# A change to a kernel

A Trainium2 kernel in raw Bass. Each change is traced through the code before it is run; then its result is given, and at the end why.

## The kernel

This version passes the check below. Parts that the changes do not touch are left out, as marked.

~~~python
from contextlib import ExitStack
import concourse.bass as bass
from concourse import mybir
ALU = mybir.AluOpType
ACT = mybir.ActivationFunctionType
F32 = mybir.dt.float32
I32 = mybir.dt.int32
AX_X, AX_XY = mybir.AxisListType.X, mybir.AxisListType.XY
P = 128
B, L, D = 4, 1024, 256
TOK = B * L
H, DH = 16, 16
F = 1024
E, HD = 8, 1024
EPS_FLOW, EPS_LN = 1e-6, 1e-5
KT = D // P
T = 512
NC = T // P
G = TOK // T
GPB = L // T
NT = TOK // P
FT = F // P
HPT = P // DH
ROW = D + 4
SLOTS = NT + E - 1
FE = HD // P
UNDER_FFN = 3
NO_TOKEN = 1 << 20
class Event:
    def __init__(self, sem, per):
        self.sem, self.per = sem, per
    def wait(self, eng, g, k):
        value = g * self.per + k
        if not isinstance(value, int) or value > 0:
            eng.wait_ge(self.sem, value)
EVENTS = {
# ... lines 37 to 41 left out
    "hg": NC, "h1": NC, "h1b": NC,
    "h1t": 2, "h1tc": 2, "w1": FT, "gelu": FT, "w2": FT, "r2": NC, "bs2": NC, "ba2": NC, "ve2": NC, "rs2": NC,
    "n2": NC, "lg2": NC, "l2": NC, "r3": NC, "bs3": NC, "ba3": NC, "ve3": NC, "rs3": NC, "xn": NC, "xr": NC,
    "xrt": NC, "xrtc": NC, "lgm": NC, "lg": NC,
}
SCHEDULE = [
    ("a_proj", 0), ("b_turn", 0), ("b_ffn", 0), ("a_dots1", 0), ("b_ffn", 1), ("a_share1", 0), ("b_ffn", 2),
    ("b_ffn", 3), ("a_dots2", 0), ("b_ffn", 4), ("a_comp", 0), ("a_share2", 0), ("b_ffn", 5), ("a_pairs", 0),
    ("b_ffn", 6), ("a_mix", 0), ("b_ffn", 7), ("a_pairs", 1), ("b_ffn", 8), ("b_tail", 0), ("a_mix", 1),
    ("b_tail", 1), ("a_pairs", 2), ("b_route", 0), ("b_tail", 2), ("a_mix", 2), ("b_logit", 0), ("b_route", 1),
    ("b_tail", 3), ("a_pairs", 3), ("b_logit", 1), ("b_route", 2), ("b_tail", 4), ("a_mix", 3), ("b_logit", 2),
    ("b_route", 3), ("b_logit", 3),
]
def all_groups(eng, steps):
    def beside(ga, half, gb):
        for name, i in SCHEDULE:
            if name in steps:
                if name[0] == "a" and ga is not None:
                    steps[name](ga, half, i)
                if name[0] == "b" and gb is not None:
                    steps[name](gb, 1 - half, i)
    beside(0, 0, None)
    beside(1, 1, 0)
    with eng.Fori(1, G // 2) as i:
        beside(i * 2, 0, i * 2 - 1)
        beside(i * 2 + 1, 1, i * 2)
    beside(None, 0, G - 1)
def build(nc, x_d, xT_d, wqkvo_d, bq_d, bk_d, bv_d, bo_d, g1_d, be1_d, w1_d, b1_d, w2_d, b2_d, g2_d, be2_d,
          rw_d, fc_d, pj_d, out_d):
    ctx = ExitStack()
    with ctx:
        def sb(name, shape, dt=F32, stack=ctx):
            return stack.enter_context(nc.sbuf_tensor(name, shape, dt))
        def sem(name):
            return ctx.enter_context(nc.semaphore(name))
        ident = sb("ident", [P, P])
        upto = sb("upto", [P, P])
        before = sb("before", [P, P])
        ones = sb("ones", [P, P])
        xr = sb("xr", [P, NT, ROW])
        logits = sb("logits", [P, NT, E])
        minus_half = sb("minus_half", [P, 1])
        early, early_i = sb("early", [P, E]), sb("early_i", [P, E], I32)
        tile_at, tile_at_i = sb("tile_at", [P, SLOTS]), sb("tile_at_i", [P, SLOTS], I32)
        part1 = ExitStack()
        def s1(name, shape, dt=F32):
            return sb(name, shape, dt, part1)
        w1 = s1("w1s", [P, KT, F])
        w2 = s1("w2s", [P, FT, D])
        rw = s1("rw", [P, KT, E])
# ... lines 92 to 95 left out
        h1b = s1("h1b", [P, 2, NC, D])
        h1T = s1("h1T", [P, KT, T])
        hT = s1("hT", [P, 2, T])
        r2, n2, lg2, l2, r3, xn = (s1(n, [P, 2, D]) for n in ("r2", "n2", "lg2", "l2", "r3", "xn"))
# ... lines 100 to 102 left out
        xrT = s1("xrT", [P, KT, P])
        empty = s1("empty", [P, ROW])
# ... lines 105 to 116 left out
        xT = s1("xT", [P, 2, KT, T])
# ... lines 118 to 140 left out
        def s2(name, shape, dt=F32):
            return sb(name, shape, dt, part2)
        xs = s2("xs", [P, 3, ROW])
# ... lines 144 to 147 left out
        res, y = s2("res", [P, 3, D]), s2("y", [P, 3, D])
        mst, mmv = s2("mst", [P, 3, 6]), s2("mmv", [P, 3, 2])
        mvare, mrstd = s2("mvare", [P, 3, 1]), s2("mrstd", [P, 3, 1])
        best, first = s2("best", [P, NT]), s2("first", [P, NT])
        hit, key, onehot = (s2(n, [P, NT, E]) for n in ("hit", "key", "onehot"))
        total, upto_tile = s2("total", [P, NT, E]), s2("upto_tile", [P, NT, E])
        count_i, filled = s2("count_i", [P, E], I32), s2("filled", [P, E])
        end, begin_at = s2("end", [P, E]), s2("begin_at", [P, E])
        place = s2("place", [P, NT, E])
        place_own, slot_f = s2("place_own", [P, NT, E]), s2("slot_f", [P, NT])
        slot = s2("slot", [P, NT], I32)
        passed, expert_f = s2("passed", [P, SLOTS, E]), s2("expert_f", [P, SLOTS])
        expert = s2("expert", [P, SLOTS], I32)
        fc = s2("fc", [P, 3, KT, HD])
        pj = s2("pj", [P, E, FE, D])
        part2.close()
        bank = [ctx.enter_context(nc.psum_tensor(f"bank{n}", [P, 512], F32)) for n in range(8)]
        pa, ps0, ps1, pm, pc, pb, po0, po1 = bank
        SUMS, CARRY = 0, 128
        BANK4 = [pa, ps0, ps1, pm]
        PAIR4 = [ps0, ps1, pa, pc]
        xs_d = nc.dram_tensor("routed_rows", [SLOTS * P, ROW], F32, kind="Internal").ap()
        ev = {name: Event(sem(name), per) for name, per in EVENTS.items()}
        S = {name: ev[name].sem for name in ev}
        weights_in, tables_in = sem("weights_in"), sem("tables_in")
        xT_in, x_in = [sem("xT_in0"), sem("xT_in1")], [sem("x_in0"), sem("x_in1")]
# ... lines 174 to 176 left out
        cleared = sem("cleared")
        experts_in = [sem(f"expert{e}_in") for e in range(E)]
        fc_in = [sem(f"fc_in{n}") for n in range(3)]
        scattered, gone = sem("scattered"), sem("gone")
        rt = sem("routing_step")
        sums_up = sem("sums_up")
        xs_in = [sem(f"xs_in{n}") for n in range(3)]
        y_out = [sem(f"y_out{n}") for n in range(3)]
        M = {name: Event(sem("m_" + name), per) for name, per in {
# ... lines 186 to 188 left out
        def apart(eng):
            eng.sem_inc(apart_sem, 1)
        def chunk(c):
            return slice(c * P, (c + 1) * P)
        def row(g, c):
            if isinstance(g, int):
                return xr[:, g * NC + c, 0:D]
            return xr[:, bass.ds(g * NC + c, 1), 0:D].rearrange("p a d -> p (a d)")
        def values(c, n):
            return vpad[:, c:c + n].rearrange("p c j (e k) -> p c (j e) k", e=2)[:, :, :, 0:DH]
        def diag(c):
            return vpad[:, c].rearrange("p j (e k) -> p j e k", e=2)[:, :, :, 0:DH]
        @block.sync
        def _(sp):
# ... lines 203 to 205 left out
            def load_xT(g, half):
                if not isinstance(g, int):
                    ev["proj"].wait(sp, g - 2, 6)
                sp.dma_start(xT[:, half], xT_d[:, :, g * T:g * T + T] if isinstance(g, int) else
                             xT_d[:, :, bass.ds(g * T, T)]).then_inc(xT_in[half], 16)
            def load_x(g, half):
                if not isinstance(g, int):
                    ev["r3"].wait(sp, g - 2, NC)
                src = x_d[:, g * NC:g * NC + NC] if isinstance(g, int) else x_d[:, bass.ds(g * NC, NC)]
                sp.dma_start(x[:, half], src).then_inc(x_in[half], 16)
# ... lines 216 to 223 left out
            sp.dma_start(rw[:], rw_d.rearrange("(k p) n -> p k n", p=P)).then_inc(tables_in, 16)
            load_xT(1, 1)
            load_x(1, 1)
            sp.wait_ge(cleared, 1)
            for a in range(3):
                n = SLOTS // 3
                sp.dma_start(xs_d.rearrange("(s p) r -> p s r", p=P)[:, a * n:a * n + n, :],
                             empty[:].unsqueeze(1).broadcast_to([P, n, ROW])).then_inc(gone, 16)
            with sp.Fori(1, G // 2) as i:
                for half in range(2):
                    load_xT(i * 2 + half, half)
                    load_x(i * 2 + half, half)
            def load_expert(e):
                sp.dma_start(pj[:, e], pj_d[e].rearrange("(k p) n -> p k n", p=P)).then_inc(experts_in[e], 16)
            ev["h1"].wait(sp, G - 1, NC)
            for e in range(UNDER_FFN, E):
                load_expert(e)
            for name in ("h1b", "l2", "xr", "lg"):
                ev[name].wait(sp, G - 1, NC)
            for e in range(UNDER_FFN):
                load_expert(e)
# ... lines 245 to 253 left out
            def load_rows(t, s):
                j = t * 3 + s
                if not isinstance(t, int):
                    M["res"].wait(sp, j - 3, 1)
                    apart(sp)
                src = xs_d[j * P:j * P + P, :] if isinstance(j, int) else xs_d[bass.ds(j * P, P), :]
                sp.dma_start(xs[:, s], src).then_inc(xs_in[s], 16)
            sp.wait_ge(rt, R_DONE)
            for s in range(3):
                load_up(0, s)
            sp.wait_ge(scattered, 16 * NT)
            for s in range(3):
                load_rows(0, s)
            with sp.Fori(1, SLOTS // 3) as t:
# ... lines 268 to 273 left out
        def _(pe):
            pe.wait_ge(weights_in, 16 * 4)
            pe.wait_ge(masks_done, 1)
            pe.wait_ge(vector_ready, TABLES)
            wq, wk, wv, wo = (wqkvo[:, n] for n in range(4))
            def project(g, half, _):
                pe.wait_ge(xT_in[half], (g - half) * 8 + 16)
                for n, w in enumerate((wq, wq, wk, wk)):
                    m = n % 2
                    if n == 0:
                        ev["r1"].wait(pe, g - 1, NC)
                    if n == 1:
                        ev["sttmp"].wait(pe, g - 1, NC)
                    if n == 2:
                        ev["sm"].wait(pe, g - 1, 4 * NC)
                    if n == 3:
                        ev["xatc"].wait(pe, g - 1, NC)
                    for k in range(KT):
                        last = nc.tensor.matmul(BANK4[n][:], w[:, k, chunk(m)], xT[:, half, k, :],
                                                start=(k == 0), stop=(k == KT - 1))
                    last.then_inc(S["proj"], 1)
                for n in range(2):
                    ev["sig"].wait(pe, g, n + 1)
                    for c in range(2):
                        for k in range(KT):
                            last = nc.tensor.matmul(BANK4[n][:, c * D:c * D + D], xT[:, half, k, chunk(2 * n + c)],
                                                    wv[:, k, :], start=(k == 0), stop=(k == KT - 1))
                    last.then_inc(S["proj"], 1)
            def dots(g, ready, done):
                ev[ready].wait(pe, g, 2)
                for c in range(NC):
# ... lines 305 to 314 left out
            def dots1(g, half, _):
                dots(g, "dot1", "hs1")
# ... lines 317 to 399 left out
            def ffn(g, half, f):
# ... lines 401 to 409 left out
                if f > 0:
                    ev["gelu"].wait(pe, g, f)
                    if f == 1:
                        ev["r2"].wait(pe, g - 1, NC)
                        ev["lg"].wait(pe, g - 1, NC)
                    for c in range(NC):
                        last = nc.tensor.matmul((po0, po1)[c // 2][:, (c % 2) * D:(c % 2) * D + D],
                                                hT[:, (f - 1) % 2, chunk(c)], w2[:, f - 1, :],
# ... lines 418 to 428 left out
            def logit(g, half, c):
                ev["xrtc"].wait(pe, g, c + 1)
                ev["r2"].wait(pe, g, 2)
                ev["lg"].wait(pe, g, c)
                for m in range(KT):
                    last = nc.tensor.matmul(po0[:, 0:E], xrT[:, m, :],
                                            rw[:, m, :], start=(m == 0), stop=(m == KT - 1))
                last.then_inc(S["lgm"], 1)
            pe.wait_ge(tables_in, 16 * 10)
            all_groups(pe, {"a_proj": project, "a_dots1": dots1, "a_share1": share1, "a_dots2": dots2,
                            "a_comp": comp_carry, "a_share2": share2, "a_pairs": pairs, "a_mix": mix,
                            "b_turn": turn, "b_ffn": ffn, "b_route": route, "b_logit": logit})
            pe.wait_ge(rt, R_ONEHOT)
            flat = onehot[:].rearrange("p t e -> p (t e)")
            nc.tensor.matmul(pa[:, 0:NT * E], before[:], flat, start=True, stop=True)
            nc.tensor.matmul(ps0[:, 0:NT * E], ones[:], flat, start=True, stop=True).then_inc(sums_up, 1)
            h_bank, x_bank, o_bank = (ps0, ps1), pa, pb
            def turn_rows(t, s):
                j = t * 3 + s
                pe.wait_ge(xs_in[s], t * 16 + 16)
                M["xsT"].wait(pe, j - 1, 1)
                for m in range(KT):
                    last = nc.tensor.transpose(x_bank[:, chunk(m)], xs[:, s, chunk(m)], ident[:])
                last.then_inc(M["turned"].sem, 1)
# ... lines 453 to 471 left out
                    last = nc.tensor.matmul(o_bank[:, 0:D], actT[:, s, f, :], pj[:, bass.ds(own, 1), f, :].rearrange("p a n -> p (a n)"),
                                            start=(f == 0), stop=(f == FE - 1))
                last.then_inc(M["down"].sem, 1)
            pe.wait_ge(rt, R_DONE)
            for e in range(E):
                pe.wait_ge(experts_in[e], 16)
            turn_rows(0, 0)
# ... lines 479 to 496 left out
        def _(act):
            act.wait_ge(weights_in, 16 * 4)
            act.wait_ge(tables_in, 16 * 10)
            def squash(g, half, _):
                for n in range(4):
                    ev["proj"].wait(act, g, n + 1)
                    dst, bias, m = (qT, bq, n) if n < 2 else (kT, bk, n - 2)
                    nc.scalar.activation(dst[:, m, :], BANK4[n][:], ACT.Sigmoid, bias=bias[:, m:m + 1])\
                        .then_inc(S["sig"], 1)
# ... lines 506 to 540 left out
                    .then_inc(S["gelu"], 1)
            def take_row(g, half, c):
                ev["xn"].wait(act, g, c + 1)
                nc.scalar.activation(row(g, c), xn[:, c % 2], ACT.Copy).then_inc(S["xr"], 1)
                ev["xrt"].wait(act, g, c + 1)
                ev["lgm"].wait(act, g, c)
                nc.scalar.activation(xrT[:].rearrange("p a b -> p (a b)"), pb[:, 0:D], ACT.Copy)\
                    .then_inc(S["xrtc"], 1)
            all_groups(act, {"a_proj": squash, "a_dots2": exps,
                             "a_share2": split_q, "a_pairs": take_k, "a_mix": take_x, "b_turn": take_h, "b_ffn": gelu,
                             "b_route": take_row})
# ... lines 552 to 569 left out
        def _(pool):
            made = [0]
            def make(ins):
                made[0] += 1
                ins.then_inc(masks, 1)
                pool.wait_ge(masks, made[0])
# ... lines 576 to 613 left out
            make(nc.gpsimd.memset(total_ex[:], 0.0))
            make(nc.gpsimd.iota(early_i[:], [[1, E]], base=-E, channel_multiplier=0))
            make(nc.gpsimd.tensor_copy(early[:], early_i[:]))
            make(nc.gpsimd.iota(tile_at_i[:], [[P, SLOTS]], base=0, channel_multiplier=0))
            make(nc.gpsimd.tensor_copy(tile_at[:], tile_at_i[:]))
            make(nc.gpsimd.memset(vpad[:], 0.0))
            pool.sem_inc(masks_done, 1)
            make(nc.gpsimd.iota(xr[:].bitcast(I32)[:, :, D:ROW], [[P, NT], [0, ROW - D]], base=0,
                                channel_multiplier=1))
            make(nc.gpsimd.memset(empty[:, 0:D], 0.0))
            make(nc.gpsimd.memset(empty[:].bitcast(I32)[:, D:ROW], NO_TOKEN))
            pool.sem_inc(cleared, 1)
            pool.wait_ge(tables_in, 16 * 10)
            def add_bo(g, half, _):
                pool.wait_ge(x_in[half], (g - half) * 8 + 16)
                ev["r1"].wait(pool, g - 1, NC)
                nc.gpsimd.tensor_tensor(xb[:], x[:, half], bo[:].unsqueeze(1).broadcast_to([P, NC, D]), ALU.add)\
                    .then_inc(S["xb"], 1)
# ... lines 632 to 643 left out
                nc.gpsimd.tensor_tensor(h1b[:, half, c], h1[:, half, c], b2[:], ALU.add).then_inc(S["h1b"], 1)
# ... lines 645 to 656 left out
                nc.gpsimd.tensor_tensor(l2[:, c % 2], lg2[:, c % 2], be2[:], ALU.add).then_inc(S["l2"], 1)
# ... lines 658 to 661 left out
                    apart(pool)
                    nc.gpsimd.tensor_scalar(qm[:, 1, m], cc[:, 0, m], parity[:, 1:2], None, ALU.mult)\
                        .then_inc(S["qm1"], 1)
            all_groups(pool, {"a_proj": add_bo, "a_share2": split_q, "a_mix": norm1, "b_tail": norm2})
            pool.wait_ge(rt, R_DONE)
            pool.wait_ge(gone, 16 * 3)
            for t in range(NT):
                nc.gpsimd.indirect_dma_start(
                    out=xs_d, out_offset=bass.IndirectOffsetOnAxis(ap=slot[:, t:t + 1], axis=0),
                    in_=xr[:, t, :], in_offset=None).then_inc(scattered, 16)
            def store(t, s):
                M["vare"].wait(pool, t * 3 + s, 1)
                nc.gpsimd.tensor_tensor(mrstd[:, s], mvare[:, s], minus_half[:], ALU.pow).then_inc(M["rstd"].sem, 1)
                M["y"].wait(pool, t * 3 + s, 1)
# ... lines 676 to 683 left out
        def _(dve):
            dve.wait_ge(masks_done, 1)
            made = [0]
            def make(ins):
                made[0] += 1
                ins.then_inc(vector_ready, 1)
                dve.wait_ge(vector_ready, made[0])
# ... lines 691 to 712 left out
            def dot(w, other, done):
                flat = cc[:, w].rearrange("p m t -> p (m t)")
                nc.vector.scalar_tensor_tensor(flat, other[:].rearrange("p m t -> p (m t)"), EPS_FLOW, flat,
                                               ALU.add, ALU.mult).then_inc(S[done], 1)
            def begin(g, half, _):
                ev["sig"].wait(dve, g, 4)
                ev["upd"].wait(dve, g - 1, NC)
                for w in range(2):
                    for m in range(KT):
                        scan(cc[:, w, m], (kT, qT)[w][:, m], EPS_FLOW if half == 0 else
                             carry1[:, 2 * w + m:2 * w + m + 1], "scan1")
                ev["scan1"].wait(dve, g, 4)
                nc.vector.tensor_copy(carry1[:].unsqueeze(2), cc[:, :, :, T - 1:T].rearrange("p w m t -> p (w m) t"))\
                    .then_inc(S["carry1"], 1)
                ev["carry1"].wait(dve, g, 1)
                dot(0, qT, "dot1")
                dot(1, kT, "dot1")
                for n in range(2):
                    ev["proj"].wait(dve, g, 5 + n)
                    nc.vector.tensor_tensor(values(2 * n, 2), BANK4[n][:].rearrange("p (c h d) -> p c h d", c=2, d=DH),
                                            bv[:].rearrange("p (h d) -> p h d", d=DH).unsqueeze(1).broadcast_to(
                                                [P, 2, H, DH]), ALU.add).then_inc(S["v"], 1)
# ... lines 735 to 821 left out
            def tail(g, half, c):
# ... lines 823 to 830 left out
                if c > 0:
# ... lines 832 to 836 left out
                    ev["xr"].wait(dve, g, d - 1)
                    ev["xrt"].wait(dve, g, d - 1)
                    norm(g, d + 1, 2, r3[:, d % 2], xn[:, d % 2], d, "xn")
            def take_logits(g, half, c):
                ev["lgm"].wait(dve, g, c + 1)
                at = logits[:, g * NC + c, :] if isinstance(g, int) else logits[:, bass.ds(g * NC + c, 1), :]\
                    .rearrange("p a e -> p (a e)")
                nc.vector.tensor_copy(at, po0[:, 0:E])\
                    .then_inc(S["lg"], 1)
            all_groups(dve, {"a_proj": begin, "a_dots1": share1, "a_share1": scaled, "a_dots2": conserve,
                             "a_comp": scale_q, "a_share2": scaled_q, "a_pairs": pairs, "a_mix": mix,
                             "b_tail": tail, "b_logit": take_logits})
            steps = [0]
            def step(ins):
                steps[0] += 1
                ins.then_inc(rt, 1)
                dve.wait_ge(rt, steps[0])
            def over_e(tile):
                return tile[:].unsqueeze(2).broadcast_to([P, NT, E])
            def over_t(tile):
                return tile[:].unsqueeze(1).broadcast_to([P, NT, E])
            ev["lg"].wait(dve, G - 1, NC)
            ev["lgm"].wait(dve, G - 1, NC)
            step(nc.vector.tensor_reduce(best[:], logits[:], AX_X, ALU.max))
            step(nc.vector.tensor_tensor(hit[:], logits[:], over_e(best), ALU.is_equal))
            step(nc.vector.tensor_tensor(key[:], hit[:], over_t(early), ALU.mult))
            step(nc.vector.tensor_reduce(first[:], key[:], AX_X, ALU.min))
            step(nc.vector.tensor_tensor(onehot[:], over_t(early), over_e(first), ALU.is_equal))
            assert steps[0] == R_ONEHOT
            dve.wait_ge(sums_up, 1)
            step(nc.vector.tensor_copy(total[:].rearrange("p t e -> p (t e)"), ps0[:, 0:NT * E]))
            for e in range(E):
                step(nc.vector.tensor_tensor_scan(upto_tile[:, :, e], ones[:, 0:NT], total[:, :, e], 0.0,
                                                  ALU.mult, ALU.add))
            step(nc.vector.tensor_scalar(count_i[:], upto_tile[:, NT - 1, :], float(P - 1), None, ALU.add))
            step(nc.vector.tensor_scalar(count_i[:], count_i[:], 7, 7, ALU.arith_shift_right,
                                         ALU.logical_shift_left))
            step(nc.vector.tensor_copy(filled[:], count_i[:]))
            step(nc.vector.tensor_tensor_scan(end[:], ones[:, 0:E], filled[:], 0.0, ALU.mult, ALU.add))
            step(nc.vector.tensor_tensor(begin_at[:], end[:], filled[:], ALU.subtract))
            step(nc.vector.tensor_tensor(place[:], upto_tile[:], total[:], ALU.subtract))
            step(nc.vector.tensor_tensor(place[:], place[:], over_t(begin_at), ALU.add))
            step(nc.vector.tensor_tensor(place[:], pa[:, 0:NT * E].rearrange("p (t e) -> p t e", e=E), place[:],
                                         ALU.add))
            step(nc.vector.tensor_tensor(place_own[:], place[:], onehot[:], ALU.mult))
            step(nc.vector.tensor_reduce(slot_f[:], place_own[:], AX_X, ALU.add))
            step(nc.vector.tensor_copy(slot[:], slot_f[:]))
            step(nc.vector.tensor_tensor(passed[:], tile_at[:].unsqueeze(2).broadcast_to([P, SLOTS, E]),
                                         end[:].unsqueeze(1).broadcast_to([P, SLOTS, E]), ALU.is_ge))
            step(nc.vector.tensor_reduce(expert_f[:], passed[:], AX_X, ALU.add))
            step(nc.vector.tensor_scalar(expert[:], expert_f[:], float(E - 1), None, ALU.min))
            assert steps[0] == R_DONE
            def square(t, s):
                j = t * 3 + s
                for n, src in enumerate((ps0, ps1)):
                    M["relu"].wait(dve, j, n + 1)
                    M["down"].wait(dve, j - 3, 1)
                    nc.vector.tensor_tensor(actT[:, s, 4 * n:4 * n + 4, :].rearrange("p f t -> p (f t)"), src[:],
                                            relu[:, n], ALU.mult).then_inc(M["act"].sem, 1)
            def finish(t, s):
                j = t * 3 + s
                M["down"].wait(dve, j, 1)
                dve.wait_ge(xs_in[s], t * 16 + 16)
                if not isinstance(t, int) or t > 0:
                    dve.wait_ge(y_out[s], t * 16)
                    apart(dve)
                nc.vector.tensor_copy(token[:, s:s + 1], xs[:, s, D:D + 1].bitcast(I32)).then_inc(M["token"].sem, 1)
                nc.vector.tensor_tensor(res[:, s], pb[:, 0:D], xs[:, s, 0:D], ALU.add).then_inc(M["res"].sem, 1)
                M["res"].wait(dve, j, 1)
                nc.vector.bn_stats(mst[:, s], res[:, s]).then_inc(M["stats"].sem, 1)
                M["stats"].wait(dve, j, 1)
                apart(dve)
                nc.vector.bn_aggr(mmv[:, s], mst[:, s]).then_inc(M["aggr"].sem, 1)
                M["aggr"].wait(dve, j, 1)
                nc.vector.tensor_scalar(mvare[:, s], mmv[:, s, 1:2], EPS_LN, None, ALU.add)\
                    .then_inc(M["vare"].sem, 1)
                M["rstd"].wait(dve, j, 1)
                nc.vector.tensor_scalar(y[:, s], res[:, s], mmv[:, s, 0:1], mrstd[:, s], ALU.subtract, ALU.mult)\
                    .then_inc(M["y"].sem, 1)
# ... lines 916 to 924 left out
                    finish(t, s)
            finish(SLOTS // 3 - 1, 2)
TABLES = 3 + 4 + 1 + 2 * 5
R_ONEHOT = 5
R_DONE = R_ONEHOT + 1 + E + 11 + 3
_INS = ["x", "xT", "wqkvo", "bq", "bk", "bv", "bo", "g1", "be1", "w1", "b1", "w2", "b2", "g2", "be2", "rw", "fc", "pj"]
def kernel(**inputs):
    import numpy as np
# ... lines 933 to 936 left out
    def columns(vector):
        return vector.reshape(-1, P).T
# ... lines 939 to 952 left out
    args = [nc.dram_tensor(n, arrays[n].shape, mybir.dt.from_np(arrays[n].dtype), kind="ExternalInput").ap()
            for n in arrays]
    out = nc.dram_tensor("out_rows", [TOK, D], F32, kind="ExternalOutput").ap()
# ... lines 956 to 959 left out
~~~

## The check

Each version is built for the chip and then run in the instruction-level simulator with its race detector on. The run must end, and the outputs must be finite and agree with the reference within bounds. A version can fail by a data race, a semaphore race, a deadlock, NaN or inf, wrong values, a read of memory that it has not written, or a refusal by the build. The simulator fills memory that was never written with NaN and refuses most reads of bytes that still belong to an earlier tile.

## Change 1, to the kernel above

~~~diff
--- before.py
+++ after.py
@@ -26,6 +26,7 @@
 FE = HD // P
 UNDER_FFN = 3
 NO_TOKEN = 1 << 20
+BEFORE_ANY = 2 * NC * 16
 class Event:
     def __init__(self, sem, per):
         self.sem, self.per = sem, per
@@ -42,30 +43,32 @@
     "hg": NC, "h1": NC, "h1b": NC,
     "h1t": 2, "h1tc": 2, "w1": FT, "gelu": FT, "w2": FT, "r2": NC, "bs2": NC, "ba2": NC, "ve2": NC, "rs2": NC,
     "n2": NC, "lg2": NC, "l2": NC, "r3": NC, "bs3": NC, "ba3": NC, "ve3": NC, "rs3": NC, "xn": NC, "xr": NC,
-    "xrt": NC, "xrtc": NC, "lgm": NC, "lg": NC,
+    "xrt": NC, "xrtc": NC, "lgm": NC, "choose": 5, "count": 1, "place": 3, "acc": 1, "slot": 1, "scattered": 16 * NC,
 }
 SCHEDULE = [
-    ("a_proj", 0), ("b_turn", 0), ("b_ffn", 0), ("a_dots1", 0), ("b_ffn", 1), ("a_share1", 0), ("b_ffn", 2),
+    ("a_proj", 0), ("c_count", 0), ("a_proj", 1), ("a_proj", 2), ("a_proj", 3), ("a_proj", 4), ("a_proj", 5),
+    ("b_turn", 0), ("b_ffn", 0), ("a_dots1", 0), ("b_ffn", 1), ("a_share1", 0), ("b_ffn", 2),
     ("b_ffn", 3), ("a_dots2", 0), ("b_ffn", 4), ("a_comp", 0), ("a_share2", 0), ("b_ffn", 5), ("a_pairs", 0),
     ("b_ffn", 6), ("a_mix", 0), ("b_ffn", 7), ("a_pairs", 1), ("b_ffn", 8), ("b_tail", 0), ("a_mix", 1),
     ("b_tail", 1), ("a_pairs", 2), ("b_route", 0), ("b_tail", 2), ("a_mix", 2), ("b_logit", 0), ("b_route", 1),
     ("b_tail", 3), ("a_pairs", 3), ("b_logit", 1), ("b_route", 2), ("b_tail", 4), ("a_mix", 3), ("b_logit", 2),
-    ("b_route", 3), ("b_logit", 3),
+    ("b_route", 3), ("b_logit", 3), ("b_choose", 0),
 ]
+LAG = {"a": 0, "b": 1, "c": 2}
 def all_groups(eng, steps):
-    def beside(ga, half, gb):
+    def period(n, half):
         for name, i in SCHEDULE:
             if name in steps:
-                if name[0] == "a" and ga is not None:
-                    steps[name](ga, half, i)
-                if name[0] == "b" and gb is not None:
-                    steps[name](gb, 1 - half, i)
-    beside(0, 0, None)
-    beside(1, 1, 0)
+                g = n - LAG[name[0]]
+                if not isinstance(n, int) or 0 <= g < G:
+                    steps[name](g, half ^ (LAG[name[0]] & 1), i)
+    period(0, 0)
+    period(1, 1)
     with eng.Fori(1, G // 2) as i:
-        beside(i * 2, 0, i * 2 - 1)
-        beside(i * 2 + 1, 1, i * 2)
-    beside(None, 0, G - 1)
+        period(i * 2, 0)
+        period(i * 2 + 1, 1)
+    period(G, 0)
+    period(G + 1, 1)
 def build(nc, x_d, xT_d, wqkvo_d, bq_d, bk_d, bv_d, bo_d, g1_d, be1_d, w1_d, b1_d, w2_d, b2_d, g2_d, be2_d,
           rw_d, fc_d, pj_d, out_d):
     ctx = ExitStack()
@@ -78,8 +81,13 @@
         upto = sb("upto", [P, P])
         before = sb("before", [P, P])
         ones = sb("ones", [P, P])
-        xr = sb("xr", [P, NT, ROW])
-        logits = sb("logits", [P, NT, E])
+        xrow = sb("xrow", [P, 2, NC, ROW])
+        best, first = sb("best", [P, NC]), sb("first", [P, NC])
+        hit, key, onehot = (sb(n, [P, NC, E]) for n in ("hit", "key", "onehot"))
+        place, place_own, slot_f = sb("place", [P, NC, E]), sb("place_own", [P, NC, E]), sb("slot_f", [P, NC])
+        slot = sb("slot", [P, 2, NC], I32)
+        acc, begin_at = sb("acc", [P, E]), sb("begin_at", [P, E])
+        begin_i = sb("begin_i", [P, E], I32)
         minus_half = sb("minus_half", [P, 1])
         early, early_i = sb("early", [P, E]), sb("early_i", [P, E], I32)
         tile_at, tile_at_i = sb("tile_at", [P, SLOTS]), sb("tile_at_i", [P, SLOTS], I32)
@@ -148,25 +156,21 @@
         res, y = s2("res", [P, 3, D]), s2("y", [P, 3, D])
         mst, mmv = s2("mst", [P, 3, 6]), s2("mmv", [P, 3, 2])
         mvare, mrstd = s2("mvare", [P, 3, 1]), s2("mrstd", [P, 3, 1])
-        best, first = s2("best", [P, NT]), s2("first", [P, NT])
-        hit, key, onehot = (s2(n, [P, NT, E]) for n in ("hit", "key", "onehot"))
-        total, upto_tile = s2("total", [P, NT, E]), s2("upto_tile", [P, NT, E])
         count_i, filled = s2("count_i", [P, E], I32), s2("filled", [P, E])
-        end, begin_at = s2("end", [P, E]), s2("begin_at", [P, E])
-        place = s2("place", [P, NT, E])
-        place_own, slot_f = s2("place_own", [P, NT, E]), s2("slot_f", [P, NT])
-        slot = s2("slot", [P, NT], I32)
+        end, unused = s2("end", [P, E]), s2("unused", [P, E])
         passed, expert_f = s2("passed", [P, SLOTS, E]), s2("expert_f", [P, SLOTS])
-        expert = s2("expert", [P, SLOTS], I32)
+        skipped, over = s2("skipped", [P, SLOTS, E]), s2("over", [P, SLOTS])
+        expert, at_tile = s2("expert", [P, SLOTS], I32), s2("at_tile", [P, SLOTS], I32)
         fc = s2("fc", [P, 3, KT, HD])
         pj = s2("pj", [P, E, FE, D])
         part2.close()
         bank = [ctx.enter_context(nc.psum_tensor(f"bank{n}", [P, 512], F32)) for n in range(8)]
         pa, ps0, ps1, pm, pc, pb, po0, po1 = bank
         SUMS, CARRY = 0, 128
+        EARLIER, TOTAL = NC * E, 2 * NC * E
         BANK4 = [pa, ps0, ps1, pm]
         PAIR4 = [ps0, ps1, pa, pc]
-        xs_d = nc.dram_tensor("routed_rows", [SLOTS * P, ROW], F32, kind="Internal").ap()
+        xs_d = nc.dram_tensor("routed_rows", [(E * NT + 1) * P, ROW], F32, kind="Internal").ap()
         ev = {name: Event(sem(name), per) for name, per in EVENTS.items()}
         S = {name: ev[name].sem for name in ev}
         weights_in, tables_in = sem("weights_in"), sem("tables_in")
@@ -177,9 +181,9 @@
         cleared = sem("cleared")
         experts_in = [sem(f"expert{e}_in") for e in range(E)]
         fc_in = [sem(f"fc_in{n}") for n in range(3)]
-        scattered, gone = sem("scattered"), sem("gone")
+        ids_next = sem("ids_next")
+        gone = sem("gone")
         rt = sem("routing_step")
-        sums_up = sem("sums_up")
         xs_in = [sem(f"xs_in{n}") for n in range(3)]
         y_out = [sem(f"y_out{n}") for n in range(3)]
         M = {name: Event(sem("m_" + name), per) for name, per in {
@@ -190,10 +194,8 @@
             eng.sem_inc(apart_sem, 1)
         def chunk(c):
             return slice(c * P, (c + 1) * P)
-        def row(g, c):
-            if isinstance(g, int):
-                return xr[:, g * NC + c, 0:D]
-            return xr[:, bass.ds(g * NC + c, 1), 0:D].rearrange("p a d -> p (a d)")
+        def wait_scattered(eng, g):
+            eng.wait_ge(S["scattered"], BEFORE_ANY + (g - 1) * NC * 16)
         def values(c, n):
             return vpad[:, c:c + n].rearrange("p c j (e k) -> p c (j e) k", e=2)[:, :, :, 0:DH]
         def diag(c):
@@ -224,21 +226,28 @@
             sp.dma_start(rw[:], rw_d.rearrange("(k p) n -> p k n", p=P)).then_inc(tables_in, 16)
             load_xT(1, 1)
             load_x(1, 1)
+            tiles_d = xs_d.rearrange("(s p) r -> p s r", p=P)
+            def empty_tiles(g):
+                for e in range(E):
+                    at = e * NT + g * NC
+                    dst = tiles_d[:, at:at + NC, :] if isinstance(g, int) else tiles_d[:, bass.ds(at, NC), :]
+                    sp.dma_start(dst, empty[:].unsqueeze(1).broadcast_to([P, NC, ROW])).then_inc(gone, 16)
             sp.wait_ge(cleared, 1)
-            for a in range(3):
-                n = SLOTS // 3
-                sp.dma_start(xs_d.rearrange("(s p) r -> p s r", p=P)[:, a * n:a * n + n, :],
-                             empty[:].unsqueeze(1).broadcast_to([P, n, ROW])).then_inc(gone, 16)
+            sp.dma_start(tiles_d[:, E * NT:E * NT + 1, :], empty[:].unsqueeze(1).broadcast_to([P, 1, ROW]))\
+                .then_inc(gone, 16)
+            for g in range(2):
+                empty_tiles(g)
             with sp.Fori(1, G // 2) as i:
                 for half in range(2):
                     load_xT(i * 2 + half, half)
                     load_x(i * 2 + half, half)
+                    empty_tiles(i * 2 + half)
             def load_expert(e):
                 sp.dma_start(pj[:, e], pj_d[e].rearrange("(k p) n -> p k n", p=P)).then_inc(experts_in[e], 16)
             ev["h1"].wait(sp, G - 1, NC)
             for e in range(UNDER_FFN, E):
                 load_expert(e)
-            for name in ("h1b", "l2", "xr", "lg"):
+            for name in ("h1b", "l2", "xr", "lgm"):
                 ev[name].wait(sp, G - 1, NC)
             for e in range(UNDER_FFN):
                 load_expert(e)
@@ -256,12 +265,14 @@
                 if not isinstance(t, int):
                     M["res"].wait(sp, j - 3, 1)
                     apart(sp)
-                src = xs_d[j * P:j * P + P, :] if isinstance(j, int) else xs_d[bass.ds(j * P, P), :]
-                sp.dma_start(xs[:, s], src).then_inc(xs_in[s], 16)
-            sp.wait_ge(rt, R_DONE)
+                at = at_tile[0:1, j:j + 1] if isinstance(j, int) else at_tile[0:1, bass.ds(j, 1)]
+                n = sp.value_load(at, min_val=0, max_val=E * NT)
+                sp.dma_start(xs[:, s], tiles_d[:, bass.ds(n, 1), :].rearrange("p a r -> p (a r)")).then_inc(xs_in[s], 16)
+            sp.wait_ge(rt, R_EXPERT)
             for s in range(3):
                 load_up(0, s)
-            sp.wait_ge(scattered, 16 * NT)
+            sp.wait_ge(rt, R_DONE)
+            sp.wait_ge(S["scattered"], BEFORE_ANY + 16 * NT)
             for s in range(3):
                 load_rows(0, s)
             with sp.Fori(1, SLOTS // 3) as t:
@@ -276,10 +287,11 @@
             pe.wait_ge(masks_done, 1)
             pe.wait_ge(vector_ready, TABLES)
             wq, wk, wv, wo = (wqkvo[:, n] for n in range(4))
-            def project(g, half, _):
-                pe.wait_ge(xT_in[half], (g - half) * 8 + 16)
-                for n, w in enumerate((wq, wq, wk, wk)):
-                    m = n % 2
+            def project(g, half, n):
+                if n == 0:
+                    pe.wait_ge(xT_in[half], (g - half) * 8 + 16)
+                if n < 4:
+                    w, m = (wq, wq, wk, wk)[n], n % 2
                     if n == 0:
                         ev["r1"].wait(pe, g - 1, NC)
                     if n == 1:
@@ -291,14 +303,14 @@
                     for k in range(KT):
                         last = nc.tensor.matmul(BANK4[n][:], w[:, k, chunk(m)], xT[:, half, k, :],
                                                 start=(k == 0), stop=(k == KT - 1))
-                    last.then_inc(S["proj"], 1)
-                for n in range(2):
-                    ev["sig"].wait(pe, g, n + 1)
+                else:
+                    ev["sig"].wait(pe, g, n - 3)
                     for c in range(2):
                         for k in range(KT):
-                            last = nc.tensor.matmul(BANK4[n][:, c * D:c * D + D], xT[:, half, k, chunk(2 * n + c)],
+                            last = nc.tensor.matmul(BANK4[n - 4][:, c * D:c * D + D],
+                                                    xT[:, half, k, chunk(2 * (n - 4) + c)],
                                                     wv[:, k, :], start=(k == 0), stop=(k == KT - 1))
-                    last.then_inc(S["proj"], 1)
+                last.then_inc(S["proj"], 1)
             def dots(g, ready, done):
                 ev[ready].wait(pe, g, 2)
                 for c in range(NC):
@@ -411,7 +423,7 @@
                     ev["gelu"].wait(pe, g, f)
                     if f == 1:
                         ev["r2"].wait(pe, g - 1, NC)
-                        ev["lg"].wait(pe, g - 1, NC)
+                        ev["acc"].wait(pe, g - 1, 1)
                     for c in range(NC):
                         last = nc.tensor.matmul((po0, po1)[c // 2][:, (c % 2) * D:(c % 2) * D + D],
                                                 hT[:, (f - 1) % 2, chunk(c)], w2[:, f - 1, :],
@@ -429,19 +441,26 @@
             def logit(g, half, c):
                 ev["xrtc"].wait(pe, g, c + 1)
                 ev["r2"].wait(pe, g, 2)
-                ev["lg"].wait(pe, g, c)
-                for m in range(KT):
-                    last = nc.tensor.matmul(po0[:, 0:E], xrT[:, m, :],
-                                            rw[:, m, :], start=(m == 0), stop=(m == KT - 1))
+                for m in range(KT):
+                    last = nc.tensor.matmul(po0[:, c * E:c * E + E], xrT[:, m, :],
+                                            rw[:, m, :], start=(m == 0), stop=(m == KT - 1), skip_group_check=True)
                 last.then_inc(S["lgm"], 1)
+            def count(g, half, _):
+                ev["choose"].wait(pe, g, 5)
+                own = onehot[:].rearrange("p c e -> p (c e)")
+                nc.tensor.matmul(po0[:, EARLIER:EARLIER + NC * E], before[:], own, start=True, stop=False,
+                                 skip_group_check=True)
+                for d in range(1, NC):
+                    nc.tensor.matmul(po0[:, EARLIER + d * E:EARLIER + NC * E], ones[:], own[:, 0:(NC - d) * E],
+                                     start=False, stop=(d == NC - 1), skip_group_check=True)
+                for c in range(NC):
+                    last = nc.tensor.matmul(po0[:, TOTAL:TOTAL + E], ones[:], own[:, c * E:c * E + E],
+                                            start=(c == 0), stop=(c == NC - 1), skip_group_check=True)
+                last.then_inc(S["count"], 1)
             pe.wait_ge(tables_in, 16 * 10)
             all_groups(pe, {"a_proj": project, "a_dots1": dots1, "a_share1": share1, "a_dots2": dots2,
                             "a_comp": comp_carry, "a_share2": share2, "a_pairs": pairs, "a_mix": mix,
-                            "b_turn": turn, "b_ffn": ffn, "b_route": route, "b_logit": logit})
-            pe.wait_ge(rt, R_ONEHOT)
-            flat = onehot[:].rearrange("p t e -> p (t e)")
-            nc.tensor.matmul(pa[:, 0:NT * E], before[:], flat, start=True, stop=True)
-            nc.tensor.matmul(ps0[:, 0:NT * E], ones[:], flat, start=True, stop=True).then_inc(sums_up, 1)
+                            "b_turn": turn, "b_ffn": ffn, "b_route": route, "b_logit": logit, "c_count": count})
             h_bank, x_bank, o_bank = (ps0, ps1), pa, pb
             def turn_rows(t, s):
                 j = t * 3 + s
@@ -472,7 +491,7 @@
                     last = nc.tensor.matmul(o_bank[:, 0:D], actT[:, s, f, :], pj[:, bass.ds(own, 1), f, :].rearrange("p a n -> p (a n)"),
                                             start=(f == 0), stop=(f == FE - 1))
                 last.then_inc(M["down"].sem, 1)
-            pe.wait_ge(rt, R_DONE)
+            pe.wait_ge(rt, R_EXPERT)
             for e in range(E):
                 pe.wait_ge(experts_in[e], 16)
             turn_rows(0, 0)
@@ -497,8 +516,8 @@
         def _(act):
             act.wait_ge(weights_in, 16 * 4)
             act.wait_ge(tables_in, 16 * 10)
-            def squash(g, half, _):
-                for n in range(4):
+            def squash(g, half, n):
+                if n < 4:
                     ev["proj"].wait(act, g, n + 1)
                     dst, bias, m = (qT, bq, n) if n < 2 else (kT, bk, n - 2)
                     nc.scalar.activation(dst[:, m, :], BANK4[n][:], ACT.Sigmoid, bias=bias[:, m:m + 1])\
@@ -541,7 +560,9 @@
                     .then_inc(S["gelu"], 1)
             def take_row(g, half, c):
                 ev["xn"].wait(act, g, c + 1)
-                nc.scalar.activation(row(g, c), xn[:, c % 2], ACT.Copy).then_inc(S["xr"], 1)
+                if c == 0:
+                    wait_scattered(act, g)
+                nc.scalar.activation(xrow[:, half, c, 0:D], xn[:, c % 2], ACT.Copy).then_inc(S["xr"], 1)
                 ev["xrt"].wait(act, g, c + 1)
                 ev["lgm"].wait(act, g, c)
                 nc.scalar.activation(xrT[:].rearrange("p a b -> p (a b)"), pb[:, 0:D], ACT.Copy)\
@@ -614,17 +635,23 @@
             make(nc.gpsimd.memset(total_ex[:], 0.0))
             make(nc.gpsimd.iota(early_i[:], [[1, E]], base=-E, channel_multiplier=0))
             make(nc.gpsimd.tensor_copy(early[:], early_i[:]))
-            make(nc.gpsimd.iota(tile_at_i[:], [[P, SLOTS]], base=0, channel_multiplier=0))
+            make(nc.gpsimd.iota(begin_i[:], [[NT * P, E]], base=0, channel_multiplier=0))
+            make(nc.gpsimd.tensor_copy(begin_at[:], begin_i[:]))
+            make(nc.gpsimd.tensor_copy(acc[:], begin_i[:]))
+            make(nc.gpsimd.iota(tile_at_i[:], [[1, SLOTS]], base=0, channel_multiplier=0))
             make(nc.gpsimd.tensor_copy(tile_at[:], tile_at_i[:]))
             make(nc.gpsimd.memset(vpad[:], 0.0))
             pool.sem_inc(masks_done, 1)
-            make(nc.gpsimd.iota(xr[:].bitcast(I32)[:, :, D:ROW], [[P, NT], [0, ROW - D]], base=0,
-                                channel_multiplier=1))
+            ids = xrow[:].rearrange("p a c r -> p (a c) r").bitcast(I32)[:, :, D:ROW]
+            make(nc.gpsimd.iota(ids, [[P, 2 * NC], [0, ROW - D]], base=-L, channel_multiplier=1))
             make(nc.gpsimd.memset(empty[:, 0:D], 0.0))
             make(nc.gpsimd.memset(empty[:].bitcast(I32)[:, D:ROW], NO_TOKEN))
             pool.sem_inc(cleared, 1)
+            pool.sem_inc(S["scattered"], BEFORE_ANY)
             pool.wait_ge(tables_in, 16 * 10)
-            def add_bo(g, half, _):
+            def add_bo(g, half, n):
+                if n > 0:
+                    return
                 pool.wait_ge(x_in[half], (g - half) * 8 + 16)
                 ev["r1"].wait(pool, g - 1, NC)
                 nc.gpsimd.tensor_tensor(xb[:], x[:, half], bo[:].unsqueeze(1).broadcast_to([P, NC, D]), ALU.add)\
@@ -662,13 +689,21 @@
                     apart(pool)
                     nc.gpsimd.tensor_scalar(qm[:, 1, m], cc[:, 0, m], parity[:, 1:2], None, ALU.mult)\
                         .then_inc(S["qm1"], 1)
-            all_groups(pool, {"a_proj": add_bo, "a_share2": split_q, "a_mix": norm1, "b_tail": norm2})
-            pool.wait_ge(rt, R_DONE)
-            pool.wait_ge(gone, 16 * 3)
-            for t in range(NT):
-                nc.gpsimd.indirect_dma_start(
-                    out=xs_d, out_offset=bass.IndirectOffsetOnAxis(ap=slot[:, t:t + 1], axis=0),
-                    in_=xr[:, t, :], in_offset=None).then_inc(scattered, 16)
+            def scatter(g, half, _):
+                wait_scattered(pool, g)
+                apart(pool)
+                mine = xrow[:, half].bitcast(I32)[:, :, D:D + 1]
+                nc.gpsimd.tensor_scalar(mine, mine, L, None, ALU.add).then_inc(ids_next, 1)
+                pool.wait_ge(ids_next, g + 1)
+                ev["xr"].wait(pool, g, NC)
+                pool.wait_ge(gone, (g + 1) * E * 16 + 16)
+                ev["slot"].wait(pool, g, 1)
+                for c in range(NC):
+                    nc.gpsimd.indirect_dma_start(
+                        out=xs_d, out_offset=bass.IndirectOffsetOnAxis(ap=slot[:, half, c:c + 1], axis=0),
+                        in_=xrow[:, half, c, :], in_offset=None).then_inc(S["scattered"], 16)
+            all_groups(pool, {"a_proj": add_bo, "a_share2": split_q, "a_mix": norm1, "b_tail": norm2,
+                              "c_count": scatter})
             def store(t, s):
                 M["vare"].wait(pool, t * 3 + s, 1)
                 nc.gpsimd.tensor_tensor(mrstd[:, s], mvare[:, s], minus_half[:], ALU.pow).then_inc(M["rstd"].sem, 1)
@@ -714,7 +749,9 @@
                 flat = cc[:, w].rearrange("p m t -> p (m t)")
                 nc.vector.scalar_tensor_tensor(flat, other[:].rearrange("p m t -> p (m t)"), EPS_FLOW, flat,
                                                ALU.add, ALU.mult).then_inc(S[done], 1)
-            def begin(g, half, _):
+            def begin(g, half, n):
+                if n < 5:
+                    return
                 ev["sig"].wait(dve, g, 4)
                 ev["upd"].wait(dve, g - 1, NC)
                 for w in range(2):
@@ -837,54 +874,60 @@
                     ev["xr"].wait(dve, g, d - 1)
                     ev["xrt"].wait(dve, g, d - 1)
                     norm(g, d + 1, 2, r3[:, d % 2], xn[:, d % 2], d, "xn")
-            def take_logits(g, half, c):
-                ev["lgm"].wait(dve, g, c + 1)
-                at = logits[:, g * NC + c, :] if isinstance(g, int) else logits[:, bass.ds(g * NC + c, 1), :]\
-                    .rearrange("p a e -> p (a e)")
-                nc.vector.tensor_copy(at, po0[:, 0:E])\
-                    .then_inc(S["lg"], 1)
+            def over_e(tile, n):
+                return tile[:].unsqueeze(2).broadcast_to([P, n, E])
+            def over_t(tile, n):
+                return tile[:].unsqueeze(1).broadcast_to([P, n, E])
+            def choose(g, half, _):
+                lg = po0[:, 0:NC * E].rearrange("p (c e) -> p c e", e=E)
+                ev["lgm"].wait(dve, g, NC)
+                nc.vector.tensor_reduce(best[:], lg, AX_X, ALU.max).then_inc(S["choose"], 1)
+                ev["choose"].wait(dve, g, 1)
+                nc.vector.tensor_tensor(hit[:], lg, over_e(best, NC), ALU.is_equal).then_inc(S["choose"], 1)
+                ev["choose"].wait(dve, g, 2)
+                nc.vector.tensor_tensor(key[:], hit[:], over_t(early, NC), ALU.mult).then_inc(S["choose"], 1)
+                ev["choose"].wait(dve, g, 3)
+                nc.vector.tensor_reduce(first[:], key[:], AX_X, ALU.min).then_inc(S["choose"], 1)
+                ev["choose"].wait(dve, g, 4)
+                nc.vector.tensor_tensor(onehot[:], over_t(early, NC), over_e(first, NC), ALU.is_equal)\
+                    .then_inc(S["choose"], 1)
+            def place_rows(g, half, _):
+                ev["count"].wait(dve, g, 1)
+                ev["acc"].wait(dve, g - 1, 1)
+                nc.vector.tensor_tensor(place[:], po0[:, EARLIER:EARLIER + NC * E].rearrange("p (c e) -> p c e", e=E),
+                                        over_t(acc, NC), ALU.add).then_inc(S["place"], 1)
+                ev["place"].wait(dve, g, 1)
+                nc.vector.tensor_tensor(place_own[:], place[:], onehot[:], ALU.mult).then_inc(S["place"], 1)
+                nc.vector.tensor_tensor(acc[:], po0[:, TOTAL:TOTAL + E], acc[:], ALU.add).then_inc(S["acc"], 1)
+                ev["place"].wait(dve, g, 2)
+                nc.vector.tensor_reduce(slot_f[:], place_own[:], AX_X, ALU.add).then_inc(S["place"], 1)
+                ev["place"].wait(dve, g, 3)
+                wait_scattered(dve, g)
+                nc.vector.tensor_copy(slot[:, half], slot_f[:]).then_inc(S["slot"], 1)
             all_groups(dve, {"a_proj": begin, "a_dots1": share1, "a_share1": scaled, "a_dots2": conserve,
                              "a_comp": scale_q, "a_share2": scaled_q, "a_pairs": pairs, "a_mix": mix,
-                             "b_tail": tail, "b_logit": take_logits})
+                             "b_tail": tail, "b_choose": choose, "c_count": place_rows})
             steps = [0]
             def step(ins):
                 steps[0] += 1
                 ins.then_inc(rt, 1)
                 dve.wait_ge(rt, steps[0])
-            def over_e(tile):
-                return tile[:].unsqueeze(2).broadcast_to([P, NT, E])
-            def over_t(tile):
-                return tile[:].unsqueeze(1).broadcast_to([P, NT, E])
-            ev["lg"].wait(dve, G - 1, NC)
-            ev["lgm"].wait(dve, G - 1, NC)
-            step(nc.vector.tensor_reduce(best[:], logits[:], AX_X, ALU.max))
-            step(nc.vector.tensor_tensor(hit[:], logits[:], over_e(best), ALU.is_equal))
-            step(nc.vector.tensor_tensor(key[:], hit[:], over_t(early), ALU.mult))
-            step(nc.vector.tensor_reduce(first[:], key[:], AX_X, ALU.min))
-            step(nc.vector.tensor_tensor(onehot[:], over_t(early), over_e(first), ALU.is_equal))
-            assert steps[0] == R_ONEHOT
-            dve.wait_ge(sums_up, 1)
-            step(nc.vector.tensor_copy(total[:].rearrange("p t e -> p (t e)"), ps0[:, 0:NT * E]))
-            for e in range(E):
-                step(nc.vector.tensor_tensor_scan(upto_tile[:, :, e], ones[:, 0:NT], total[:, :, e], 0.0,
-                                                  ALU.mult, ALU.add))
-            step(nc.vector.tensor_scalar(count_i[:], upto_tile[:, NT - 1, :], float(P - 1), None, ALU.add))
-            step(nc.vector.tensor_scalar(count_i[:], count_i[:], 7, 7, ALU.arith_shift_right,
-                                         ALU.logical_shift_left))
+            ev["acc"].wait(dve, G - 1, 1)
+            step(nc.vector.tensor_tensor(filled[:], acc[:], begin_at[:], ALU.subtract))
+            step(nc.vector.tensor_scalar(count_i[:], filled[:], float(P - 1), None, ALU.add))
+            step(nc.vector.tensor_scalar(count_i[:], count_i[:], 7, None, ALU.arith_shift_right))
             step(nc.vector.tensor_copy(filled[:], count_i[:]))
             step(nc.vector.tensor_tensor_scan(end[:], ones[:, 0:E], filled[:], 0.0, ALU.mult, ALU.add))
-            step(nc.vector.tensor_tensor(begin_at[:], end[:], filled[:], ALU.subtract))
-            step(nc.vector.tensor_tensor(place[:], upto_tile[:], total[:], ALU.subtract))
-            step(nc.vector.tensor_tensor(place[:], place[:], over_t(begin_at), ALU.add))
-            step(nc.vector.tensor_tensor(place[:], pa[:, 0:NT * E].rearrange("p (t e) -> p t e", e=E), place[:],
-                                         ALU.add))
-            step(nc.vector.tensor_tensor(place_own[:], place[:], onehot[:], ALU.mult))
-            step(nc.vector.tensor_reduce(slot_f[:], place_own[:], AX_X, ALU.add))
-            step(nc.vector.tensor_copy(slot[:], slot_f[:]))
             step(nc.vector.tensor_tensor(passed[:], tile_at[:].unsqueeze(2).broadcast_to([P, SLOTS, E]),
-                                         end[:].unsqueeze(1).broadcast_to([P, SLOTS, E]), ALU.is_ge))
+                                         over_t(end, SLOTS), ALU.is_ge))
             step(nc.vector.tensor_reduce(expert_f[:], passed[:], AX_X, ALU.add))
             step(nc.vector.tensor_scalar(expert[:], expert_f[:], float(E - 1), None, ALU.min))
+            assert steps[0] == R_EXPERT
+            step(nc.vector.tensor_scalar(unused[:], filled[:], -1.0, float(NT), ALU.mult, ALU.add))
+            step(nc.vector.tensor_tensor(skipped[:], passed[:], over_t(unused, SLOTS), ALU.mult))
+            step(nc.vector.tensor_reduce(over[:], skipped[:], AX_X, ALU.add))
+            step(nc.vector.tensor_tensor(over[:], over[:], tile_at[:], ALU.add))
+            step(nc.vector.tensor_scalar(at_tile[:], over[:], float(E * NT), None, ALU.min))
             assert steps[0] == R_DONE
             def square(t, s):
                 j = t * 3 + s
@@ -925,8 +968,8 @@
                     finish(t, s)
             finish(SLOTS // 3 - 1, 2)
 TABLES = 3 + 4 + 1 + 2 * 5
-R_ONEHOT = 5
-R_DONE = R_ONEHOT + 1 + E + 11 + 3
+R_EXPERT = 8
+R_DONE = R_EXPERT + 5
 _INS = ["x", "xT", "wqkvo", "bq", "bk", "bv", "bo", "g1", "be1", "w1", "b1", "w2", "b2", "g2", "be2", "rw", "fc", "pj"]
 def kernel(**inputs):
     import numpy as np
~~~

### Trace

1. Diff in order.
   - `BEFORE_ANY` = 2*4*16 = 128. Event `lg` goes; `choose` 5, `count`, `place` 3, `acc`, `slot` and `scattered` 64 arrive.
   - SCHEDULE splits `a_proj` into six, adds `c_count` at lag 2 and `b_choose` at the end. `period` replaces `beside`.
   - `xrow` [P,2,4,260] replaces `xr` and `logits`. Routing tiles shrink to NC and move to `ctx`; `over`, `skipped`, `at_tile` are added in part 2.
   - `routed_rows` grows to 257 tiles. `ids_next` is added; `sums_up` goes.
   - SP: `empty_tiles(g)` issues eight DMAs on `gone`. `load_rows` reads a tile number from `at_tile`.
   - PE: `project` by step, logits at columns c*E of `po0`, `count` at columns 32 to 71.
   - ACT: `squash` by step; `take_row` writes `xrow`.
   - Pool: new iotas, `sem_inc(S["scattered"], BEFORE_ANY)`, and `scatter`.
   - DVE: `choose`, `place_rows`, a shorter final chain; R_EXPERT = 8, R_DONE = 13.

2. Periods. G = 8. Period 0 has a(0); period 1 a(1), b(0); period 2 a(2), b(1), c(0). The Fori covers periods 2 to 7. Period 8 has b(7), c(6); period 9 c(7). Half for b is flipped and for c kept: c(0) in period 2 has half 0, c(7) in period 9 half 1. All match g mod 2.

3. Can the new order deadlock? In period n PE runs project 0, count(n-2), project 1 to 5. `count` needs `choose` of n-2, issued by DVE at the end of period n-1. DVE does nothing in `begin` until n = 5, so `place_rows` comes first and needs from other engines only `count` and the scatter count. Pool does `add_bo`, then `scatter`, which needs `slot` from `place_rows`. `take_row(g)` in period g+1 needs scatter(g-2), issued in period g. No cycle appears.

4. `po0`. `logit` now omits the `lg` wait, but each c writes its own 8 columns and nobody reads until `ev["lgm"].wait(dve, g, NC)`. `ev["r2"].wait(pe, g, 2)` covers the FFN reads of `po0`. `count` waits for `choose` 5, after both reads of the logits. The FFN of the next group waits for `ev["acc"].wait(pe, g - 1, 1)`; the place read finished before that through `place` 1. The DVE accesses and the PE writes of this bank are thus ordered.

5. Accumulation bits in `count`. `before` over columns 32 to 63 has start=True. The three `ones` products at 40, 48 and 56 add where bits are set. Only then does TOTAL's start=True clear the bank's bits; EARLIER takes no more matmuls, so its data stand. For chunk 3 the sum adds chunks 0, 1 and 2: d=1 gives 2, d=2 gives 1, d=3 gives 0. Correct, and 72 columns fit in 512.

6. Routing tiles reused between groups. `onehot` of g-1 is read by `count(g-1)` and `place_own(g-1)`; both finished before `choose(g)`, by `count` and `place` 2. `best`, `first`, `hit` and `key` are guarded by the five waits. `acc` is updated after place 1 completes, and the next group waits for `acc`. Start values come from `begin_i` by `make`, before `masks_done`. Clean.

7. Token ids. iota gives p + 128*n - 1024, n = 0..7. The first `+ L` on half 0 gives 0..511, on half 1 512..1023; group 2 gives 1024 upward. Pool waits for the old scatter before the add and for `ids_next` g+1 after it. Values stay below 2^24. ACT writes columns 0:D and Pool column D, so they do not overlap.

8. Final numbers. `filled` = acc - begin_at, plus 127, shifted by 7: tiles per expert. `over` = t + sum over passed of (32 - filled): for expert k, 32k plus the offset inside it. Past all experts it is at least 256, clamped to 256, the empty tile. Step counts: eight steps to `expert`, five more to `at_tile`. `load_rows` comes after `rt` R_DONE, so its `value_load` sees written bytes.

9. Space. `xr` took 33,280 bytes per partition and `xrow` takes 8,320; NT-sized tiles shrink. No pressure. Part 2 overlays part 1: DVE's first part 2 write follows `acc` of group 7, hence `lgm` of group 7; `lgm` replaces `lg` before SP loads experts 0 to 2, and covers `rw` and `xrT`. `route` and other readers are partly left out, and their lines are not judged.

10. `gone`. Increments: one DMA for the last tile, then `empty_tiles(0)` with eight and `empty_tiles(1)` with eight, issued back to back without a wait: 16, then up to 144, then up to 272. The reader is `pool.wait_ge(gone, (g + 1) * E * 16 + 16)`: 144 at g = 0, 272 at g = 1. Can only group 0's DMAs make 144? Nothing orders `empty_tiles(1)` behind the completion of `empty_tiles(0)`. The Trainium skill's DMA page says completion is not FIFO per issuing engine, and that when DMAs in flight share a semaphore, a wait for an intermediate total can pass before the earlier one has landed. The old code waited for 48 of 48, a total. Now 144 is an intermediate value and increments of group 1 can help meet it, unless another edge closes that.

11. Does some other edge close it? `empty_tiles(2)` waits for `proj` and `r3` of group 0, compute events that say nothing about `gone`. `scatter(0)` also waits `xr` and `slot`. If no other edge covers the fills, a late fill of tile e*32 could overwrite scattered rows, so a DRAM race would lie behind the same wait. In real time the fills are long done, so values would probably be right.

12. `scattered`. ACT in period 3, `take_row(2)`, waits for 128 + 64 = 192. Pool's `scatter(0)` in period 2 makes four DMAs and `scatter(1)` in period 3 four more; before the latter, `wait_scattered(pool, 1)` asks only 128, which the `sem_inc` already supplied. So groups 0 and 1 can be in flight together, and 192 can be met by increments of group 1 while a group 0 DMA still reads `xrow` half 0 or `slot`. The DVE and Pool waits of group 2 have the same form. A second instance; the initial 128 itself only offsets the counts. The final wait, 128 + 512, is a total and sound.

13. Weighing. Arithmetic, PSUM order, buffers and schedule hold. The one open fault is counting several in-flight DMAs on one semaphore with intermediate thresholds, likely met first at `gone` >= 144 and then at `scattered` >= 192. The passing code kept a semaphore per half or slot (`xT_in`, `x_in`, `xs_in`, `y_out`) or waited for totals. The forecast is a semaphore race, with the reservation that the checker may treat DMAs of one queue as finishing in order.

Verdict before the run: it fails with a semaphore race (chance of passing: 36 in 100).

### Result

The version produced NaN or inf.

~~~text
NonfiniteError: xrow has 384 nan elements, 1.153846153846154%
~~~

## Trying a fix

The message's total follows from its percentage: 384 / 0.0115384615 = 33,280 = 128 * 260, one `xrow[:, half, c, :]` as a scatter reads it. Its 384 NaN are 128 * 3, three columns on every partition. The new iota, with `base=-L`, fills all four columns `D:ROW` with p + 128n - 1024, which lies between -1024 and -1. Such an int32 has its top bits all ones, so read as F32 it is NaN. In `scatter`, `+ L` reaches only `D:D + 1`; step 7 checked that column alone, and columns D+1 to D+3 stay negative. The old iota began at 0. A repair can make all four columns nonnegative before `indirect_dma_start`. Widening the add to `D:ROW` does so for both halves and keeps the ids; no other printed iota start survives negative into an F32 DMA.

~~~diff
--- before.py
+++ after.py
@@ -693,5 +693,5 @@
                 wait_scattered(pool, g)
                 apart(pool)
-                mine = xrow[:, half].bitcast(I32)[:, :, D:D + 1]
+                mine = xrow[:, half].bitcast(I32)[:, :, D:ROW]
                 nc.gpsimd.tensor_scalar(mine, mine, L, None, ALU.add).then_inc(ids_next, 1)
                 pool.wait_ge(ids_next, g + 1)
~~~

The first add on each half yields 0 to 1023 in all four columns, later ones at most 4095: small positive bit patterns, finite as F32. ACT still writes only `0:D`, and the existing waits cover the wider write. No count or space changes. The remaining risk is steps 10 to 12: partial totals on `gone` and `scattered` may now show as a semaphore race. The stopped run had passed the first `gone` wait, which clears it only if races are reported at once. Chance of passing: 42 in 100.

The patched version stopped with an error in the simulator.

~~~text
RuntimeError: Attempt to update semaphore #177 scattered in software dma but it must start at 0 and instead its value is 128
~~~

### A second try, on top of the first

The first fault is gone: the scatter's rows are finite, and a second one that the NaN hid now shows. A semaphore that a software DMA raises must be 0 at its first such use, but `pool.sem_inc(S["scattered"], BEFORE_ANY)` puts 2 * 4 * 16 = 128 there before the first `indirect_dma_start`. The offset kept `(g - 1) * NC * 16` from going to -64 at group 0. A semaphore per half supplies that without an offset: `(g - half) * NC * 8` is 0, 0, 64, 64 for groups 0 to 3. It also cures step 12, since an uncounted scatter of one half follows every wait for the earlier one. Step 10's `gone` is split likewise, and SP waits for a half's earlier fills before issuing more.

~~~diff
--- before.py
+++ after.py
@@ -27,5 +27,4 @@
 UNDER_FFN = 3
 NO_TOKEN = 1 << 20
-BEFORE_ANY = 2 * NC * 16
 class Event:
     def __init__(self, sem, per):
@@ -44,5 +43,5 @@
     "h1t": 2, "h1tc": 2, "w1": FT, "gelu": FT, "w2": FT, "r2": NC, "bs2": NC, "ba2": NC, "ve2": NC, "rs2": NC,
     "n2": NC, "lg2": NC, "l2": NC, "r3": NC, "bs3": NC, "ba3": NC, "ve3": NC, "rs3": NC, "xn": NC, "xr": NC,
-    "xrt": NC, "xrtc": NC, "lgm": NC, "choose": 5, "count": 1, "place": 3, "acc": 1, "slot": 1, "scattered": 16 * NC,
+    "xrt": NC, "xrtc": NC, "lgm": NC, "choose": 5, "count": 1, "place": 3, "acc": 1, "slot": 1,
 }
 SCHEDULE = [
@@ -183,5 +182,6 @@
         fc_in = [sem(f"fc_in{n}") for n in range(3)]
         ids_next = sem("ids_next")
-        gone = sem("gone")
+        scattered = [Event(sem(f"scattered{n}"), 8 * NC) for n in range(2)]
+        gone = [sem("gone0"), sem("gone1")]
         rt = sem("routing_step")
         xs_in = [sem(f"xs_in{n}") for n in range(3)]
@@ -195,6 +195,6 @@
         def chunk(c):
             return slice(c * P, (c + 1) * P)
-        def wait_scattered(eng, g):
-            eng.wait_ge(S["scattered"], BEFORE_ANY + (g - 1) * NC * 16)
+        def wait_scattered(eng, g, half):
+            scattered[half].wait(eng, g - half, 0)
         def values(c, n):
             return vpad[:, c:c + n].rearrange("p c j (e k) -> p c (j e) k", e=2)[:, :, :, 0:DH]
@@ -228,19 +228,21 @@
             load_x(1, 1)
             tiles_d = xs_d.rearrange("(s p) r -> p s r", p=P)
-            def empty_tiles(g):
+            def empty_tiles(g, half):
+                if not isinstance(g, int):
+                    sp.wait_ge(gone[half], (g - half) * (E * 8) + 16 * (1 - half))
                 for e in range(E):
                     at = e * NT + g * NC
                     dst = tiles_d[:, at:at + NC, :] if isinstance(g, int) else tiles_d[:, bass.ds(at, NC), :]
-                    sp.dma_start(dst, empty[:].unsqueeze(1).broadcast_to([P, NC, ROW])).then_inc(gone, 16)
+                    sp.dma_start(dst, empty[:].unsqueeze(1).broadcast_to([P, NC, ROW])).then_inc(gone[half], 16)
             sp.wait_ge(cleared, 1)
             sp.dma_start(tiles_d[:, E * NT:E * NT + 1, :], empty[:].unsqueeze(1).broadcast_to([P, 1, ROW]))\
-                .then_inc(gone, 16)
+                .then_inc(gone[0], 16)
             for g in range(2):
-                empty_tiles(g)
+                empty_tiles(g, g)
             with sp.Fori(1, G // 2) as i:
                 for half in range(2):
                     load_xT(i * 2 + half, half)
                     load_x(i * 2 + half, half)
-                    empty_tiles(i * 2 + half)
+                    empty_tiles(i * 2 + half, half)
             def load_expert(e):
                 sp.dma_start(pj[:, e], pj_d[e].rearrange("(k p) n -> p k n", p=P)).then_inc(experts_in[e], 16)
@@ -273,5 +275,6 @@
                 load_up(0, s)
             sp.wait_ge(rt, R_DONE)
-            sp.wait_ge(S["scattered"], BEFORE_ANY + 16 * NT)
+            for half in range(2):
+                scattered[half].wait(sp, G, 0)
             for s in range(3):
                 load_rows(0, s)
@@ -562,5 +565,5 @@
                 ev["xn"].wait(act, g, c + 1)
                 if c == 0:
-                    wait_scattered(act, g)
+                    wait_scattered(act, g, half)
                 nc.scalar.activation(xrow[:, half, c, 0:D], xn[:, c % 2], ACT.Copy).then_inc(S["xr"], 1)
                 ev["xrt"].wait(act, g, c + 1)
@@ -648,5 +651,4 @@
             make(nc.gpsimd.memset(empty[:].bitcast(I32)[:, D:ROW], NO_TOKEN))
             pool.sem_inc(cleared, 1)
-            pool.sem_inc(S["scattered"], BEFORE_ANY)
             pool.wait_ge(tables_in, 16 * 10)
             def add_bo(g, half, n):
@@ -691,5 +693,5 @@
                         .then_inc(S["qm1"], 1)
             def scatter(g, half, _):
-                wait_scattered(pool, g)
+                wait_scattered(pool, g, half)
                 apart(pool)
                 mine = xrow[:, half].bitcast(I32)[:, :, D:ROW]
@@ -697,10 +699,10 @@
                 pool.wait_ge(ids_next, g + 1)
                 ev["xr"].wait(pool, g, NC)
-                pool.wait_ge(gone, (g + 1) * E * 16 + 16)
+                pool.wait_ge(gone[half], (g - half) * (E * 8) + E * 16 + 16 * (1 - half))
                 ev["slot"].wait(pool, g, 1)
                 for c in range(NC):
                     nc.gpsimd.indirect_dma_start(
                         out=xs_d, out_offset=bass.IndirectOffsetOnAxis(ap=slot[:, half, c:c + 1], axis=0),
-                        in_=xrow[:, half, c, :], in_offset=None).then_inc(S["scattered"], 16)
+                        in_=xrow[:, half, c, :], in_offset=None).then_inc(scattered[half].sem, 16)
             all_groups(pool, {"a_proj": add_bo, "a_share2": split_q, "a_mix": norm1, "b_tail": norm2,
                               "c_count": scatter})
@@ -903,5 +905,5 @@
                 nc.vector.tensor_reduce(slot_f[:], place_own[:], AX_X, ALU.add).then_inc(S["place"], 1)
                 ev["place"].wait(dve, g, 3)
-                wait_scattered(dve, g)
+                wait_scattered(dve, g, half)
                 nc.vector.tensor_copy(slot[:, half], slot_f[:]).then_inc(S["slot"], 1)
             all_groups(dve, {"a_proj": begin, "a_dots1": share1, "a_share1": scaled, "a_dots2": conserve,
~~~

Both scatter semaphores start at 0 and end at 4 * 64 = 256, which SP awaits as 8 * 32. `gone[0]` runs 144, 272, 400, 528 and `gone[1]` 128 to 512, matching Pool's and SP's waits; SP's new wait needs only earlier fills, so no cycle appears. Two more semaphores are allocated. Still untried are `value_load` from `at_tile`, the `po0` reuse and the final numbers, where a further hidden fault could lie. Chance of passing: 62 in 100.

The patched version passed the check.

The run confirms that finite rows, scatter semaphores that start at 0 and the split counts together pass; the version was not run on a chip. The two patches together cure both reported faults. Splitting `gone` was tested only with the rest, and no run reported a race on the shared counts. SP now holds a half's next fills, and the loads behind them, until that half's earlier fills have landed.

## Why change 1 failed

Two rules decide. The check refuses a nonfinite float that a DMA reads, and an fp32 whose exponent bits are all ones and whose mantissa is not zero is NaN. The old base of 0 kept the ids tiny finite floats. The printed readers take only `0:D` and `D:D + 1` of a row, and an uncast DMA moves bytes, so by the printed lines this fault would not harm a chip, and the wider add is needed only by the check.

The second rule is on the Trainium skill's DMA page: a DMA's semaphore is dedicated and must be 0 at its first DMA use. The old `scattered` was raised by DMAs alone and awaited once, at its total.

The trace in hindsight. Step 7 missed the first fault. It closed with "ACT writes columns 0:D and Pool column D, so they do not overlap". It treated the id as one column and never asked what the iota's `[0, ROW - D]` leaves in the other three, although `in_=xrow[:, half, c, :]` carries all 260 columns uncast.

Step 12 was too quick in saying that the initial 128 "only offsets the counts". The second run refused exactly that start value, and the line that sets it was in the diff.

Steps 10 and 12 also name shared counts that no run reported; the runs do not settle whether the checker would have flagged the one on `scattered`. Their sums, 144, 272 and 192, recount correctly. An increment that a wait did not count is safe if it is ordered after the wait or after the counted increments, and on `scattered` group 1's were ordered after neither. The patched version splits the counts by half, and SP waits for 144 on `gone[0]` before it issues group 2's fills. Step 13 was wrong to call this "The one open fault", having missed two faults that stop the run before any scatter completes.

To carry over. When integers stored in a float tile change their range, decode every stored column's bit pattern as fp32 at the moment a float-typed DMA reads it, including padding columns that a later update does not touch. Check too that a semaphore raised by software DMAs is still 0 at the first of them.
